# A change to a kernel

A Trainium2 kernel in raw Bass. Each change is traced through the code before it is run; then its result is given, and at the end why.

## The inputs

The reference program's inputs, by name, type and shape:

~~~text
L0_attn_hidden_states: float32 [1, 1024, 256]
L0_attn_Wq: float32 [256, 256]
L0_attn_Wk: float32 [256, 64]
L0_attn_Wv: float32 [256, 64]
L0_attn_Wo: float32 [256, 256]
L0_ffn_gate_w: float32 [60, 256]
L0_ffn_shared_gate_w: float32 [1, 256]
L0_ffn_w13: float32 [60, 352, 256]
L0_ffn_w2: float32 [60, 256, 176]
L0_ffn_se_gate_up_w: float32 [1408, 256]
L0_ffn_se_down_w: float32 [256, 704]
L0_c: float32 [1, 256]
L0_wmod: float32 [256, 1536]
~~~

## The kernel

This version passes the check below. Parts that the changes do not touch are left out, as marked.

~~~python
import concourse.bass as bass
from concourse import mybir
from contextlib import ExitStack
def adaln_layer(nc, x_in, cos_in, sin_in, c_in, wmod_in, wqkv_in, wo_in, wr_in, segu_in, sedn_in,
                w13_in, w2_in, xdisp, ychoice, out):
    f32, bf16, i32, u32 = mybir.dt.float32, mybir.dt.bfloat16, mybir.dt.int32, mybir.dt.uint32
    ALU, ACT, AX = mybir.AluOpType, mybir.ActivationFunctionType, mybir.AxisListType
    S, D = x_in.shape
    P = 128
    NT, NC = S // P, D // P
    HD, NH, NG = 16, 16, 4
    HP = 32
    Q_PARTS, K_PARTS = "hhhmml", "hmlhmh"
    SR = 6 * HD
    SM = SR + 2
    QKV = (NH + 2 * NG) * HD
    NE, TOPK = 60, 4
    I13 = w13_in.shape[2] // NC
    I = I13 // 2
    IC = I // 2
    ISH = segu_in.shape[1] // 2
    SHH = ISH // 2
    NSC = (ISH + P - 1) // P
    SLAST = ISH - (NSC - 1) * P
    MAXOV = (S * TOPK) // P - 1
    EPS = 1e-5
    RING = 10
    LAPS = NE // RING
    BUFS = 5
    U = 2 * NG
    LEAD = NT + 1
    STEPS = U * NT
    Q_FILL, O_FILL = [4 * LEAD], []
    fills = 4 * LEAD + 2
    for n in range(STEPS):
        half = 2 * (n + LEAD < STEPS)
        fills += half
        if n % NT == 2 and n > NT:
            fills += 1
            O_FILL.append(fills)
        if n % NT == NT - 1 and n < STEPS - 1:
            fills += 2
            Q_FILL.append(fills)
        fills += half
    EARLY = NT - 1
    AT_BANK, WO_BANK, H2_BANK = (4, 5, 5, 7), (7, 4, 4, 5), (5, 7, 7, 4)
    NB = xdisp.shape[0] // P
    POOL_TILES = (2, 5)
    RW = D + 1
    N_EMPTY = BUFS + 1
    ctx = ExitStack()
    with ctx:
        def sb(name, shape, dt=f32):
            return ctx.enter_context(nc.sbuf_tensor(name, shape, dt))
        def ps(name, shape):
            return ctx.enter_context(nc.psum_tensor(name, shape, f32))
        def sem(name):
            return ctx.enter_context(nc.semaphore(name))
        x = sb("x", [P, NT, D])
        xh = sb("xh", [P, NT, RW])
        hT = sb("hT", [P, NC, S])
        qkv = sb("qkv", [P, NT, QKV])
        QS = sb("QS", [P, NT, NH, SR], bf16)
        QT = sb("QT", [P, NH, S], bf16)
        KT = sb("KT", [P, NG, S], bf16)
        MS = sb("MS", [P, 2, 4, 4, 2], bf16)
        negm = sb("negm", [P, 2, 4, 4])
        SC = sb("SC", [P, 2048])
        VA = sb("VA", [P, NT, NG, HP])
        QSf = QS[:, :, :, :].rearrange("p t h c -> p (t h c)").bitcast(f32)
        PT = [QSf[:, 2048 * b:2048 * b + 2048].rearrange("p (j q) -> p j q", j=4) for b in range(3)]
        OT = sb("OT", [P, 512])
        MOD = sb("MOD", [P, 6, D])
        modc = sb("modc", [P, 6, NC])
        wide = sb("wide", [P, NC * 6 * D])
        wqkv = sb("wqkv", [P, NC, QKV])
        wo = sb("wo", [P, NC, D])
        wr = sb("wr", [P, NC, NE + 1])
        segu = sb("segu", [P, NC, 2 * ISH])
# ... lines 80 to 85 left out
        upper = sb("upper", [P, P], bf16)
        onesb = sb("onesb", [P, P], bf16)
        cosr = sb("cosr", [P, NT, 4])
        sinr = sb("sinr", [P, NT, 4])
        ccol = sb("ccol", [P, 4, NC])
        stats = sb("stats", [P, NT, 6])
        mv = sb("mv", [P, NT, 2])
        veps = sb("veps", [P, NT])
        mhalf = sb("mhalf", [P, NT])
        rstd = sb("rstd", [P, NT])
        mx = sb("mx", [P, 2, 4, 4, 2])
        rsum = sb("rsum", [P, 2, 4, 4])
        iota_i = sb("iota_i", [P, NE], i32)
        iotaf = sb("iotaf", [P, NE])
        place_i = sb("place_i", [P, TOPK, NT], u32)
        spare_i = sb("spare_i", [P, BUFS], u32)
        zero = sb("zero", [P, 2], u32)
        yplace = sb("yplace", [P, BUFS], u32)
        top = sb("top", [P, NT, 8])
        topi = sb("topi", [P, NT, 8], u32)
        topf = sb("topf", [P, NT, 8])
        sgate = sb("sgate", [P, 2, NT])
        slotk = sb("slotk", [P, NT * TOPK])
        sloti = sb("sloti", [P, NT * TOPK], u32)
        novi = sb("novi", [1, 1], i32)
        ovei = sb("ovei", [1, MAXOV + 1], i32)
        KS = SC[:, :].bitcast(bf16)[:, 0:NT * NG * (SM + 2)].rearrange("p (t g c) -> p t g c", t=NT, g=NG)
        crep = SC[:, 1600:1600 + NC * P].rearrange("p (c n) -> p c n", c=NC)
        rt = xh[:, :, :].rearrange("p t n -> p (t n)")[:, 0:16 * (NH + NG) * 4].rearrange("p (k t n) -> p k t n", k=4, t=4)
        small = wqkv[:, :, :].rearrange("p c n -> p (c n)")
        empty = SC[:, 0:BUFS * RW].rearrange("p (b n) -> p b n", b=BUFS)
        grid = NT * NE
        probs = SC[:, 0:grid].rearrange("p (t e) -> p t e", t=NT)
        slot = SC[:, grid:2 * grid].rearrange("p (t e) -> p t e", t=NT)
        mask = SC[:, :].bitcast(bf16)[:, 4 * grid:5 * grid].rearrange("p (t e) -> p t e", t=NT)
        gt = SC[:, 3 * grid:3 * grid + NE * (NT - 1)].rearrange("p (e k) -> p e k", e=NE)
        gtmp = OT[:, 0:2 * D].rearrange("p (k n) -> p k n", k=2)
        wog = wide[:, 0:NC * D].rearrange("p (c n) -> p c n", c=NC)
        AT = qkv[:, :, :].rearrange("p t n -> p (t n)")[:, 0:NT * D].rearrange("p (t n) -> p t n", t=NT)
        QTf = QT[:, :, :].rearrange("p h s -> p (h s)").bitcast(f32)
        SH = QTf[:, 0:NT * D].rearrange("p (t n) -> p t n", t=NT)
        OH = QTf[:, 2048:2048 + NT * TOPK * NE].rearrange("p (t k e) -> p t k e", t=NT, k=TOPK)
        PR = QTf[:, 4096:4096 + NT * TOPK * NE].rearrange("p (t k e) -> p t k e", t=NT, k=TOPK)
        h2T = QTf[:, 6144:6144 + NC * S].rearrange("p (c s) -> p c s", c=NC)
        rows3 = lambda v: v.rearrange("p (t n) -> p t n", t=NT)
        XC = [xh, rows3(QSf[:, 0:NT * RW]), rows3(QSf[:, NT * RW:2 * NT * RW]),
              rows3(qkv[:, :, :].rearrange("p t n -> p (t n)")[:, 0:NT * RW])]
        at = [0]
        def carve(rows, width, n):
            at[0] += width * n
            return [QSf[0:rows, at[0] - width * (n - b):at[0] - width * (n - b) + width] for b in range(n)]
        XG, YS, XGT = carve(P, RW, BUFS), carve(P, D, BUFS), carve(P, D, 2)
        SL, HS, HST = carve(P, I, 2), carve(P, I, 2), carve(IC, 2 * P, 2)
        wmod = wide[:, :].rearrange("p (c n) -> p c n", c=NC)
        shg = wide[:, 0:ISH]
        shh = [wide[:, ISH * (1 + b):ISH * (2 + b)] for b in range(2)]
        shT = wide[:, 3 * ISH:3 * ISH + NSC * P].rearrange("p (c n) -> p c n", c=NSC)
        ringf = w13[:, :, :].rearrange("p r n -> p (r n)")
        KTf = KT[:, :, :].rearrange("p h s -> p (h s)").bitcast(f32)
        YG = [v[:, TOPK * D * b:TOPK * D * (b + 1)].rearrange("p (k n) -> p k n", k=TOPK)
              for v, b in [(ringf, b) for b in range(NT - 2)] + [(KTf, 0), (KTf, 1)]]
        EP = [ps(f"EP{p}", [P, 2, 512]) for p in range(2)]
        M2 = ps("M2", [P, 2, 512])
        PV = ps("PV", [P, 512])
        M3 = ps("M3", [P, 512])
        BANK = [EP[0][:, 0], EP[0][:, 1], EP[1][:, 0], EP[1][:, 1], M2[:, 0], M2[:, 1], PV[:, :], M3[:, :]]
        MR = [BANK[4], BANK[5], BANK[7]]
        ld_x, ld_c, ld_rope, ld_mod = [sem("ld_x0"), sem("ld_x1")], sem("ld_c"), sem("ld_rope"), [sem("ld_mod0"), sem("ld_mod1")]
        ld_qkv, ld_wo, ld_wr, ld_sh = sem("ld_qkv"), sem("ld_wo"), sem("ld_wr"), sem("ld_sh")
        ld_w = [sem(f"ld_w{r}") for r in range(RING // 2)]
        empty_st, empty_ok = sem("empty_st"), sem("empty_ok")
        s_place, s_placed, s_xc, m_place = sem("s_place"), sem("s_placed"), sem("s_xc"), sem("m_place")
        s_ident, s_const, s_iota, s_pad, s_rstd, s_va, s_ks = (sem(n) for n in ("s_ident", "s_const", "s_iota", "s_pad", "s_rstd", "s_va", "s_ks"))
        s_ec, s_crep, s_mod, s_modev, s_modc, s_mod1 = (sem(n) for n in ("s_ec", "s_crep", "s_mod", "s_modev", "s_modc", "s_mod1"))
        s_var, s_h, s_tr, s_trev = (sem(n) for n in ("s_var", "s_h", "s_tr", "s_trev"))
        s_qkv, s_qkvev, s_rope, s_split, s_qz, s_qs, s_qa = (sem(n) for n in ("s_qkv", "s_qkvev", "s_rope", "s_split", "s_qz", "s_qs", "s_qa"))
        s_qk, s_qkd, s_qkA, s_qkD = (sem(n) for n in ("s_qk", "s_qkd", "s_qkA", "s_qkD"))
        m_fill, m_free, a_free, s_negm = sem("m_fill"), sem("m_free"), sem("a_free"), sem("s_negm")
        e_fill, e_done, pv_step = sem("e_fill"), sem("e_done"), sem("pv_step")
        s_at, s_atev, s_wog, s_ao, s_x1 = (sem(n) for n in ("s_at", "s_atev", "s_wog", "s_ao", "s_x1"))
        s_var2, s_h2, s_tr2, s_tr2ev = (sem(n) for n in ("s_var2", "s_h2", "s_tr2", "s_tr2ev"))
        s_lg, s_ld, s_pe, s_mask, s_rank, s_cnt, s_slot, s_disp = (sem(n) for n in ("s_lg", "s_ld", "s_pe", "s_mask", "s_rank", "s_cnt", "s_slot", "s_disp"))
# ... lines 168 to 174 left out
        def q_unit(n):
            return divmod(n, 2)
        QK = [(0, True, 0), (0, False, 0), (0, False, 2), (0, True, 2)] + [(0, False, j) for j in range(4, NH, 2)] + \
             [(1, False, 0), (1, False, 2), (1, True, 2)] + [(1, False, j) for j in range(4, NH, 2)]
        QK_FIRST, QK_H1 = 4, 10
        QK_DVE = (1, True, 0)
        tt0, tt1 = slice(0, NT // 2), slice(NT // 2, NT)
        q0, q1 = (qkv[:, tt, 0:NH * HD].rearrange("p t (h d) -> p t h d", d=HD) for tt in (tt0, tt1))
        def q0_part(c, i=None):
            o = HD * (Q_PARTS.index(c) if i is None else i)
            return QS[:, tt0, :, o:o + HD]
        def q1_part(c):
            return QS[:, tt1, :, HD * Q_PARTS.index(c):HD * Q_PARTS.index(c) + HD]
        def qk_evac(item, bank):
            h, is_k, j = item
            rows = SM if is_k else SR
            return ((KT if is_k else QT)[0:rows, j:j + 2, 512 * h:512 * h + 512],
                    bank[0:rows, :].bitcast(bf16).rearrange("p (j s) -> p j s", j=2))
        @block.sync
        def _(sp):
# ... lines 195 to 204 left out
            sp.dma_start(wmod[:, :, 2 * D:6 * D], wm[:, :, 2 * D:6 * D]).then_inc(ld_mod[1], 16)
            sp.dma_start(wo[:, :, :], wo_in.rearrange("(c p) n -> p c n", p=P)).then_inc(ld_wo, 16)
            sp.dma_start(wr[:, :, :], wr_in.rearrange("(c p) n -> p c n", p=P)).then_inc(ld_wr, 16)
            sp.dma_start(segu[:, :, :], segu_in.rearrange("(c p) n -> p c n", p=P)).then_inc(ld_sh, 16)
# ... lines 209 to 211 left out
            def load_pair(e, k):
                sp.dma_start(w13[:, k:k + 2, :], w13_in[bass.ds(e, 2), :, :].rearrange("e p n -> p e n")).then_inc(ld_w[k // 2], 16)
                sp.dma_start(w2[:, k:k + 2, :], w2_in[bass.ds(e, 2), :, :].rearrange("e p n -> p e n")).then_inc(ld_w[k // 2], 16)
# ... lines 215 to 218 left out
            for b in range(BUFS):
                sp.dma_start(xdisp[0:full * P, :].rearrange("(a b p) n -> b p a n", b=BUFS, p=P)[b],
                             empty[:, b, :].unsqueeze(1).to_broadcast([P, full // BUFS, RW])).then_inc(empty_st, 16)
            sp.dma_start(xdisp[full * P:, :].rearrange("(b p) n -> p b n", p=P), empty[:, 0:NB - full, :]).then_inc(empty_st, 16)
            def load_rows(e, b):
                sp.dma_start(XG[b], xdisp[bass.ds(e * P, P), :]).then_inc(xg_ld[b], 16)
            def expert(e, k, weights, rows):
                if weights and k % 2 == 0:
                    sp.wait_ge(m_y, e - 2)
                    load_pair(e + 6, (k + 6) % RING)
                if rows:
                    sp.wait_ge(m_xt, e + 1)
                    sp.wait_ge(m_place, e + 1)
                    load_rows(e + BUFS, k % BUFS)
            def overflow_weights(b, done):
                x = sp.value_load(ovei[0:1, bass.ds(b, 1)], min_val=0, max_val=NE - 1)
                sp.dma_start(w13[:, 0, :], w13_in[bass.ds(x, 1), :, :].rearrange("e p n -> p (e n)")).then_inc(done, 16)
                sp.dma_start(w2[:, 0, :], w2_in[bass.ds(x, 1), :, :].rearrange("e p n -> p (e n)")).then_inc(done, 16)
# ... lines 237 to 271 left out
        def _(pool):
# ... lines 273 to 312 left out
            for h in range(2):
# ... lines 314 to 316 left out
                pool.wait_ge(s_tr2, 2 * h + 2)
                pool.tensor_tensor(xh[:, tt, 0:D], xh[:, tt, 0:D], MOD[:, 4:5, :].to_broadcast([P, 4, D]), ALU.mult).then_inc(s_xm, 1)
                pool.wait_ge(s_xm, 2 * h + 1)
                pool.tensor_tensor(xh[:, tt, 0:D], xh[:, tt, 0:D], MOD[:, 3:4, :].to_broadcast([P, 4, D]), ALU.add).then_inc(s_xm, 1)
            pool.wait_ge(s_at, NT // 2)
            for k in range(TOPK):
# ... lines 323 to 328 left out
            for t in range(NT):
                if t == 2:
                    pool.wait_ge(s_slot, 2)
                for k in range(TOPK):
                    i = t * TOPK + k
                    pool.indirect_dma_start(out=xdisp, out_offset=bass.IndirectOffsetOnAxis(ap=sloti[:, i:i + 1], axis=0),
                                            in_=XC[k][:, t, :], in_offset=None).then_inc(s_disp, 16)
            pool.wait_ge(s_sh, EARLY)
            pool.tensor_tensor(x[:, 0:EARLY, :], x[:, 0:EARLY, :], SH[:, 0:EARLY, :], ALU.add).then_inc(s_base, 1)
            def send(e, b, ld, n, sent):
                pool.wait_ge(ld, n)
                if sent is not None:
                    pool.wait_ge(y_st[b], sent)
                pool.tensor_tensor(yplace[:, b:b + 1], XG[b][:, D:RW].bitcast(u32), zero[:, 0:1], ALU.add).then_inc(m_place, 1)
                pool.wait_ge(m_place, e + 1)
                pool.wait_ge(m_yev, e + 1)
                pool.tensor_tensor(zero[:, 1:2], zero[:, 0:1], zero[:, 0:1], ALU.add)
                pool.indirect_dma_start(out=ychoice, out_offset=bass.IndirectOffsetOnAxis(ap=yplace[:, b:b + 1], axis=0),
                                        in_=YS[b], in_offset=None).then_inc(y_st[b], 16)
            for e in range(BUFS):
                send(e, e, xg_ld[e], 16, None)
            with pool.Fori(1, NE // BUFS) as o:
                for b in range(BUFS):
# ... lines 352 to 358 left out
            for n, t in enumerate(POOL_TILES):
                pool.wait_ge(s_weighted, TOPK * (n + 1))
                for k in range(TOPK):
                    ins = pool.tensor_tensor(x[:, t, :], x[:, t, :], YG[t][:, k, :], ALU.add)
                    if k < TOPK - 1:
                        ins.then_inc(s_acc, 1)
# ... lines 365 to 367 left out
        def _(act):
            act.wait_ge(ld_c, 16)
            nc.scalar.activation(ccol[:, 1, :], ccol[:, 0, :], ACT.Exp, scale=-1.0).then_inc(s_ec, 1)
            def modulated(dst, bank, tp, k):
                for c in range(NC):
                    ins = nc.scalar.activation(dst[:, c, 256 * tp:256 * tp + 256].rearrange("p (t n) -> p t n", t=2),
                                               bank.rearrange("p (t c n) -> p t c n", t=2, c=NC)[:, :, c, :], ACT.Identity,
                                               scale=modc[:, k + 1, c:c + 1], bias=modc[:, k, c:c + 1])
                return ins
            act.wait_ge(s_modc, 1)
            def rows_T1(tp):
                act.wait_ge(s_tr, tp + 1)
                modulated(hT, BANK[3 + tp], tp, 0).then_inc(s_trev, 1)
# ... lines 381 to 386 left out
                act.wait_ge(s_qkv, t + 1)
                nc.scalar.activation(qkv[:, t, :], BANK[(7 + t) % 8][:, 0:QKV], ACT.Copy).then_inc(s_qkvev, 1)
                if t == 5:
                    act.wait_ge(s_rope, 1)
                    nc.scalar.activation(q0_part("h"), q0, ACT.Copy).then_inc(s_qz, 1)
                if t == 6:
                    act.wait_ge(s_qz, 1)
                    nc.scalar.activation(q0_part("h", 1), q0_part("h"), ACT.Copy)
            nc.scalar.activation(q0_part("h", 2), q0_part("h"), ACT.Copy)
            act.wait_ge(s_qz, 2)
            nc.scalar.activation(q0_part("m"), q0, ACT.Copy).then_inc(s_qz, 1)
            act.wait_ge(s_qz, 3)
            nc.scalar.activation(q0_part("m", 4), q0_part("m"), ACT.Copy).then_inc(s_qa, 1)
            act.wait_ge(s_mod, 2)
            for b in range(2):
                nc.scalar.activation(MOD[:, 2 + 2 * b:4 + 2 * b, :], BANK[4 + b].rearrange("p (b n) -> p b n", b=2), ACT.Copy).then_inc(s_modev, 1)
            nc.scalar.activation(modc[:, 3:5, :], BANK[3][:, 2 * NC:4 * NC].rearrange("p (k c) -> p k c", k=2), ACT.Copy).then_inc(s_modev, 1)
            def take_max(u):
                g, qh = q_unit(u)
                for i in range(2):
                    f = Q_FILL[u] - 1 + i
                    act.wait_ge(m_fill, f)
                    src = MR[(f - 1) % 3][SR:SM, :].bitcast(bf16).rearrange("p (j s) -> p j s", j=2)
                    nc.scalar.activation(QT[SR:SM, 4 * g + 2 * i:4 * g + 2 * i + 2, 512 * qh:512 * qh + 512], src, ACT.Copy).then_inc(a_free, 1)
            for n, item in enumerate(QK):
                if n == QK_FIRST - 1:
                    act.wait_ge(s_rope, 2)
                    nc.scalar.activation(q1_part("h"), q1, ACT.Copy).then_inc(s_qs, 1)
                if n == QK_FIRST:
                    act.wait_ge(s_qs, 2)
                    nc.scalar.activation(q1_part("m"), q1, ACT.Copy).then_inc(s_qs, 1)
                if n == QK_H1:
                    act.wait_ge(s_qs, 4)
                    for i in (1, 2, 4):
                        ins = nc.scalar.activation(QS[:, tt1, :, HD * i:HD * i + HD], q1_part(Q_PARTS[i]), ACT.Copy)
                    ins.then_inc(s_qa, 1)
                if n == len(QK) - 1:
                    take_max(0)
                act.wait_ge(s_qk, n + 1)
                dst, src = qk_evac(item, BANK[n % 4])
                nc.scalar.activation(dst, src, ACT.Copy).then_inc(s_qkA, 1)
            def attention_T(tp):
                act.wait_ge(s_at, tp + 1)
                for c in range(NC):
                    ins = nc.scalar.activation(hT[:, c, 256 * tp:256 * tp + 256].rearrange("p (t n) -> p t n", t=2),
                                               BANK[AT_BANK[tp]].rearrange("p (t c n) -> p t c n", t=2, c=NC)[:, :, c, :], ACT.Copy)
                ins.then_inc(s_trev, 1)
            def rows_T2(tp):
                act.wait_ge(s_tr2, tp + 1)
                modulated(h2T, BANK[H2_BANK[tp]], tp, 3).then_inc(s_tr2ev, 1)
            def row_copies(h):
                act.wait_ge(s_xm, 2 * h + 2)
                tt = slice(4 * h, 4 * h + 4)
                for k in range(1, TOPK):
                    ins = nc.scalar.activation(XC[k][:, tt, 0:D], xh[:, tt, 0:D], ACT.Copy)
                ins.then_inc(s_xc, 1)
            def router_exp(h):
                act.wait_ge(s_ld, h + 1)
                tt = slice(4 * h, 4 * h + 4)
                nc.scalar.activation(probs[:, tt, :], probs[:, tt, :], ACT.Exp).then_inc(s_pe, 1)
            for n in range(STEPS):
                for p in range(2):
                    if p == 1 and n % NT == 1 and n > NT:
                        u = n // NT - 1
                        act.wait_ge(pv_step, NT * (u + 1))
                        if u:
                            act.wait_ge(m_fill, O_FILL[u - 1])
                        nc.scalar.activation(OT[:, :], PV[:, :], ACT.Copy).then_inc(s_atev, 1)
                    if p == 1 and n % NT == NT - 1 and n < STEPS - 1:
                        take_max(n // NT + 1)
                    act.wait_ge(e_fill, 2 * n + p + 1)
                    if n >= 3 and p == 0:
                        act.wait_ge(pv_step, n - 2)
                    nc.scalar.activation(PT[n % 3][:, 2 * p:2 * p + 2, :], EP[p][:, :, :], ACT.Exp, scale=HD ** -0.5).then_inc(e_done, 1)
                if n == STEPS - 5:
                    attention_T(0)
                    attention_T(1)
            act.wait_ge(pv_step, STEPS)
            act.wait_ge(m_fill, O_FILL[U - 2])
            nc.scalar.activation(OT[:, :], PV[:, :], ACT.Copy).then_inc(s_atev, 1)
            act.wait_ge(s_mod1, 1)
            rows_T2(0)
            rows_T2(1)
# ... lines 470 to 479 left out
            def shared_evac(t):
                act.wait_ge(s_shtr, t + 1)
                if t:
                    act.wait_ge(s_dn, t)
                nc.scalar.activation(shT[:, 0:4, :], BANK[4].rearrange("p (c n) -> p c n", c=4), ACT.Copy)
                nc.scalar.activation(shT[:, 4, :], BANK[5][:, 0:P], ACT.Copy)
                nc.scalar.activation(shT[0:SLAST, 5, :], BANK[5][0:SLAST, P:2 * P], ACT.Copy).then_inc(s_shT, 1)
            def shared_silu(t):
                act.wait_ge(s_gate, t + 1)
                if t:
                    act.wait_ge(s_shh, t)
                nc.scalar.activation(shg.rearrange("p (a n) -> p a n", a=2), EP[0][:, :, 0:SHH], ACT.Silu).then_inc(s_silu, 1)
# ... lines 492 to 500 left out
            def silu(e, b, first=False):
                act.wait_ge(m_gu, e + 1)
                if not first:
                    act.wait_ge(m_h, e - 1)
                nc.scalar.activation(SL[b], BANK[b][:, 0:I], ACT.Silu).then_inc(m_silu, 1)
# ... lines 506 to 529 left out
        def _(dve):
            count = [0]
            def then(ins):
                count[0] += 1
                ins.then_inc(dv, 1)
                dve.wait_ge(dv, count[0])
            def statistics(h, var_sem):
                for t in range(4 * h, 4 * h + 4):
                    ins = nc.vector.bn_stats(stats[:, t, :], x[:, t, :])
                then(ins)
                for t in range(4 * h, 4 * h + 4):
                    ins = nc.vector.bn_aggr(mv[:, t, :], stats[:, t, :])
                then(ins)
                nc.vector.tensor_scalar(veps[:, 4 * h:4 * h + 4], mv[:, 4 * h:4 * h + 4, 1], EPS, None, ALU.add).then_inc(var_sem, 1)
            def normalise(h, done):
                for t in range(4 * h, 4 * h + 4):
                    ins = nc.vector.tensor_scalar(xh[:, t, 0:D], x[:, t, :], mv[:, t, 0:1], rstd[:, t:t + 1], ALU.subtract, ALU.mult)
                ins.then_inc(done, 1)
            dve.wait_ge(s_ec, 1)
            then(nc.vector.tensor_scalar(ccol[:, 2, :], ccol[:, 1, :], 1.0, None, ALU.add))
            then(nc.vector.reciprocal(ccol[:, 2, :], ccol[:, 2, :]))
            then(nc.vector.tensor_tensor(ccol[:, 3, :], ccol[:, 0, :], ccol[:, 2, :], ALU.mult))
            dve.wait_ge(s_const, 1)
            for c in range(NC):
                ins = nc.vector.tensor_scalar(crep[:, c, :], ones[:, :], ccol[:, 3, c:c + 1], None, ALU.mult)
            ins.then_inc(s_crep, 1)
            for h in range(2):
                dve.wait_ge(ld_x[h], 16)
                statistics(h, s_var)
            for h in range(2):
                dve.wait_ge(s_rstd, h + 1)
                normalise(h, s_h)
                if h == 0:
                    dve.wait_ge(s_mod, 1)
                    nc.vector.tensor_copy(modc[:, 0, :], BANK[0][:, 0:NC])
                    nc.vector.tensor_scalar(modc[:, 1, :], BANK[0][:, NC:2 * NC], 1.0, None, ALU.add).then_inc(s_modc, 1)
            dve.wait_ge(ld_rope, 32)
            dve.wait_ge(s_tr, NT // 2)
            for h in range(2):
# ... lines 569 to 571 left out
                a, b = pr[:, :, :, 0:4, 0], pr[:, :, :, 0:4, 1]
                cs = [w[:, tt, :].unsqueeze(2).to_broadcast([P, 4, NH + NG, 4]) for w in (cosr, sinr)]
                R = [rt[:, k].rearrange("p t (h i) -> p t h i", i=4) for k in range(4)]
                nc.vector.tensor_tensor(R[0], a, cs[0], ALU.mult)
                nc.vector.tensor_tensor(R[1], b, cs[1], ALU.mult)
                nc.vector.tensor_tensor(R[2], a, cs[1], ALU.mult)
                then(nc.vector.tensor_tensor(R[3], b, cs[0], ALU.mult))
                nc.vector.tensor_tensor(a, R[0], R[1], ALU.subtract)
                nc.vector.tensor_tensor(b, R[2], R[3], ALU.add).then_inc(s_rope, 1)
                dve.wait_ge(s_rope, h + 1)
                if h:
# ... lines 583 to 597 left out
            dve.wait_ge(s_qkd, 1)
            dst, src = qk_evac(QK_DVE, BANK[6])
            nc.vector.tensor_copy(dst, src).then_inc(s_qkD, 1)
            ring, taken = [0], [0]
            def take():
                ring[0] += 1
                taken[0] += 1
                dve.wait_ge(m_fill, ring[0])
                return MR[(ring[0] - 1) % 3]
            def row_max(k, heads):
                u, s = divmod(k, NT)
                for j in heads:
                    src = take()
                    nc.vector.reduce_max(mx[:, u % 2, s // 2, j, s % 2:s % 2 + 1], src, AX.X).then_inc(m_free, 1)
            def minus_max(u):
                dve.wait_ge(m_free, taken[0])
                m, part = negm[:, u % 2], MS[:, u % 2]
                then(nc.vector.tensor_reduce(out=m, in_=mx[:, u % 2], axis=AX.X, op=ALU.max, negate=True))
                then(nc.vector.tensor_copy(part[:, :, :, 0], m))
                nc.vector.tensor_tensor(part[:, :, :, 1], m, part[:, :, :, 0], ALU.subtract).then_inc(s_negm, 1)
            def take_output(u):
                g, qh = q_unit(u)
                bank = take()
                if u == U - 1:
                    bank = BANK[4]
                o = bank.rearrange("p (t j c) -> p t j c", t=4, j=4)
                then(nc.vector.reciprocal(rsum[:, u % 2], o[:, :, :, HD]))
                nc.vector.tensor_tensor(AT[:, 4 * qh:4 * qh + 4, 4 * HD * g:4 * HD * (g + 1)].rearrange("p t (j d) -> p t j d", j=4),
                                        o[:, :, :, 0:HD], rsum[:, u % 2].unsqueeze(3).to_broadcast([P, 4, 4, HD]), ALU.mult).then_inc(m_free, 1)
            for k in range(LEAD):
                row_max(k, (2, 3))
                if k == LEAD - 1:
                    ring[0] += 2
                row_max(k, (0, 1))
                if k % NT == NT - 1:
                    minus_max(k // NT)
            dve.wait_ge(s_modev, 3)
            nc.vector.tensor_scalar(MOD[:, 4, :], MOD[:, 4, :], 1.0, None, ALU.add)
            nc.vector.tensor_scalar(modc[:, 4, :], modc[:, 4, :], 1.0, None, ALU.add).then_inc(s_mod1, 1)
            for k in (2, 5):
                g0 = gtmp[:, 0, :]
                g1 = gtmp[:, 1, :]
                nc.vector.tensor_scalar(g0, MOD[:, k, :], 0.0, 2.0, ALU.is_ge, ALU.mult)
                then(nc.vector.scalar_tensor_tensor(out=g1, in0=MOD[:, k, :], scalar=-1.0, in1=MOD[:, k, :], op0=ALU.mult, op1=ALU.max))
                then(nc.vector.tensor_scalar(g1, g1, 0.25, None, ALU.max))
                then(nc.vector.scalar_tensor_tensor(out=MOD[:, k, :], in0=g0, scalar=-1.0, in1=g1, op0=ALU.add, op1=ALU.mult))
            dve.wait_ge(ld_wo, 16)
            nc.vector.tensor_tensor(wog[:, :, :], wo[:, :, :], MOD[:, 2:3, :].to_broadcast([P, NC, D]), ALU.mult).then_inc(s_wog, 1)
            for n in range(STEPS):
                k = n + LEAD
                if k < STEPS:
                    row_max(k, (2, 3))
                if n % NT == 2 and n > NT:
                    take_output(n // NT - 1)
                if n % NT == NT - 1 and n < STEPS - 1:
                    ring[0] += 2
                if k < STEPS:
                    row_max(k, (0, 1))
                    if k % NT == NT - 1:
                        minus_max(k // NT)
            def second_norm(h):
                for tp in (2 * h, 2 * h + 1):
                    dve.wait_ge(s_ao, tp + 1)
                    nc.vector.tensor_tensor(x[:, 2 * tp:2 * tp + 2, :], x[:, 2 * tp:2 * tp + 2, :],
                                            BANK[WO_BANK[tp]].rearrange("p (t n) -> p t n", t=2), ALU.add).then_inc(s_x1, 1)
                dve.wait_ge(s_x1, 2 * h + 2)
                statistics(h, s_var2)
                dve.wait_ge(s_rstd, h + 3)
                normalise(h, s_h2)
            def shared_mul(t):
                dve.wait_ge(s_silu, t + 1)
                dve.wait_ge(s_up, t + 1)
                if t >= 2:
                    dve.wait_ge(s_shtr, t - 1)
                nc.vector.tensor_tensor(shh[t % 2].rearrange("p (a n) -> p a n", a=2), shg.rearrange("p (a n) -> p a n", a=2),
                                        EP[1][:, :, 0:SHH], ALU.mult).then_inc(s_shh, 1)
            def shared_out(t):
                dve.wait_ge(s_dn, t + 1)
                nc.vector.scalar_tensor_tensor(out=SH[:, t, :], in0=BANK[6 + t % 2][:, 0:D], scalar=sgate[:, 0, t:t + 1],
                                               in1=MOD[:, 5, :], op0=ALU.mult, op1=ALU.mult).then_inc(s_sh, 1)
            lg = BANK[6][:, 0:NT * (NE + 1)].rearrange("p (t e) -> p t e", t=NT)
            sm = small
            mxl, sml = sm[:, 0:NT], sm[:, NT:2 * NT]
            def router(h):
                tt = slice(4 * h, 4 * h + 4)
                wide4 = lambda v: v[:, tt].unsqueeze(2).to_broadcast([P, 4, NE])
                dve.wait_ge(s_lg, h + 1)
                then(nc.vector.reduce_max(mxl[:, tt], lg[:, tt, 0:NE], AX.X))
# ... lines 686 to 689 left out
                then(nc.vector.reciprocal(sml[:, tt], sml[:, tt]))
                then(nc.vector.tensor_tensor(probs[:, tt, :], probs[:, tt, :], wide4(sml), ALU.mult))
                if h:
                    shared_mul(0)
                for t in range(4 * h, 4 * h + 4):
                    ins = nc.vector.max(top[:, t, :], probs[:, t, :])
                then(ins)
                for t in range(4 * h, 4 * h + 4):
# ... lines 698 to 700 left out
                for t in range(4 * h, 4 * h + 4):
                    ins = nc.vector.tensor_tensor(OH[:, t], iotaf[:, :].unsqueeze(1).to_broadcast([P, TOPK, NE]),
                                                  topf[:, t, 0:TOPK].unsqueeze(2).to_broadcast([P, TOPK, NE]), ALU.is_equal)
                then(ins)
                nc.vector.tensor_reduce(out=mask[:, tt, :], in_=OH[:, tt].rearrange("p t k e -> p t e k"), axis=AX.X, op=ALU.max).then_inc(s_mask, 1)
            dve.wait_ge(empty_st, 16 * N_EMPTY)
            dve.wait_ge(s_iota, 2)
# ... lines 708 to 711 left out
            router(1)
            then(nc.vector.tensor_scalar(sgate[:, 1, :], sgate[:, 0, :], 1.0, None, ALU.add))
            then(nc.vector.reciprocal(sgate[:, 0, :], sgate[:, 1, :]))
            shared_mul(1)
            cnt, nov, inc, off, base = (sm[:, 64 * (k + 1):64 * (k + 1) + NE] for k in range(5))
            thr = sm[:, 400:400 + NT - 1]
            nc.vector.tensor_scalar(thr, iotaf[:, 1:NT], float(P), None, ALU.mult)
            then(nc.vector.tensor_scalar(base, iotaf[:, :], float(P), None, ALU.mult))
            dve.wait_ge(s_rank, 1)
            rank = BANK[7][:, 0:NT * NE].rearrange("p (t e) -> p t e", t=NT)
            nc.vector.tensor_copy(cnt, BANK[6][:, 0:NE]).then_inc(s_cnt, 1)
            dve.wait_ge(s_cnt, 1)
            then(nc.vector.tensor_tensor(gt, cnt.unsqueeze(2).to_broadcast([P, NE, NT - 1]),
                                         thr.unsqueeze(1).to_broadcast([P, NE, NT - 1]), ALU.is_gt))
            then(nc.vector.reduce_sum(nov, gt, AX.X))
            then(nc.vector.tensor_tensor_scan(inc, ones[:, 0:NE], nov, 0.0, ALU.mult, ALU.add))
            then(nc.vector.tensor_tensor(off, inc, nov, ALU.subtract))
            then(nc.vector.tensor_scalar(off, off, float(P), float(P * (NE - 1)), ALU.mult, ALU.add))
            then(nc.vector.tensor_tensor(off, off, base, ALU.subtract))
            nc.vector.scalar_tensor_tensor(out=slot[:, :, :], in0=rank, scalar=float(P), in1=off.unsqueeze(1).to_broadcast([P, NT, NE]),
                                           op0=ALU.is_ge, op1=ALU.mult)
            then(nc.vector.tensor_tensor(probs[:, :, :], rank, base.unsqueeze(1).to_broadcast([P, NT, NE]), ALU.add))
            then(nc.vector.tensor_tensor(slot[:, :, :], slot[:, :, :], probs[:, :, :], ALU.add))
            for a, b in ((0, 2), (2, NT)):
                k = slice(TOPK * a, TOPK * b)
                then(nc.vector.tensor_tensor(PR[:, a:b], OH[:, a:b], slot[:, a:b, :].unsqueeze(2).to_broadcast([P, b - a, TOPK, NE]), ALU.mult))
                then(nc.vector.reduce_sum(slotk[:, k], PR[:, a:b].rearrange("p t k e -> p (t k) e"), AX.X))
                nc.vector.tensor_copy(sloti[:, k], slotk[:, k]).then_inc(s_slot, 1)
                if a == 0:
                    shared_mul(2)
                    shared_out(0)
            nc.vector.tensor_scalar(novi[0:1, 0:1], inc[0:1, NE - 1:NE], 1.0, None, ALU.max)
            ove = PR.rearrange("p t k e -> p (t k) e")[0:1, 0:MAXOV]
            then(nc.vector.tensor_tensor(ove, inc[0:1, :].unsqueeze(1).to_broadcast([1, MAXOV, NE]),
                                         iotaf[0:1, 0:MAXOV].unsqueeze(2).to_broadcast([1, MAXOV, NE]), ALU.is_le))
            then(nc.vector.reduce_sum(slotk[0:1, 0:MAXOV], ove, AX.X))
            nc.vector.tensor_scalar(ovei[0:1, 0:MAXOV], slotk[0:1, 0:MAXOV], float(NE - 1), None, ALU.min).then_inc(s_slot, 1)
            shared_out(1)
            for t in range(3, EARLY):
                shared_mul(t)
                shared_out(t - 1)
            def hidden_T(e1, b):
                dve.wait_ge(m_ht, e1)
                nc.vector.tensor_copy(HST[b], BANK[4 + b][0:IC, 0:2 * P]).then_inc(m_htev, 1)
            def rows_T(e1, b):
                dve.wait_ge(m_xt, e1)
                nc.vector.tensor_copy(XGT[b], BANK[2 + b][:, 0:D]).then_inc(m_xtev, 1)
            def hidden(e1, b):
                dve.wait_ge(m_silu, e1)
                nc.vector.tensor_tensor(HS[b], SL[b], BANK[b][:, I:2 * I], ALU.mult).then_inc(m_h, 1)
            def result(e, k, sent):
                dve.wait_ge(m_y, e + 1)
                if sent is not None:
                    dve.wait_ge(y_st[k % BUFS], sent)
                nc.vector.tensor_tensor(YS[k % BUFS], BANK[6 + k % 2][:, 0:D], MOD[:, 5, :], ALU.mult).then_inc(m_yev, 1)
            def expert(e, k, prev, nxt):
                if prev:
                    hidden_T(e, 1 - k % 2)
                if nxt:
                    rows_T(e + 2, 1 - k % 2)
                hidden(e + 1, k % 2)
# ... lines 773 to 775 left out
            for k in range(RING):
                expert(k, k, prev=k > 0, nxt=k > 0)
                if k >= 2:
                    result(k - 2, k - 2, 16 * ((k - 2) // BUFS) if k - 2 >= BUFS else None)
            with dve.Fori(1, LAPS - 1) as o:
                for k in range(RING):
# ... lines 782 to 797 left out
            def combine(tiles):
                for t in tiles:
                    dve.wait_ge(s_yg[t], 16)
                for k in range(TOPK):
                    for t in tiles:
                        ins = nc.vector.scalar_tensor_tensor(out=x[:, t, :], in0=YG[t][:, k, :], scalar=top[:, t, k:k + 1],
                                                             in1=x[:, t, :], op0=ALU.mult, op1=ALU.add)
                        if k == TOPK - 1:
                            ins.then_inc(s_fin, 1)
                    if k < TOPK - 1:
                        then(ins)
# ... lines 809 to 812 left out
            for t in range(EARLY, NT):
                shared_out(t)
                dve.wait_ge(s_sh, t + 1)
                then(nc.vector.tensor_tensor(x[:, t, :], x[:, t, :], SH[:, t, :], ALU.add))
            combine((3, 4))
            combine((6,))
            combine((7,))
        @block.tensor
        def _(pe):
            mm, tr = nc.tensor.matmul, nc.tensor.transpose
            I_ = ident[:, :]
            def transpose_tiles(src, bank, tp):
                for t in range(2):
                    for c in range(NC):
                        o = (t * NC + c) * P
                        ins = tr(bank[:, o:o + P], src[:, 2 * tp + t, c * P:(c + 1) * P], I_)
                return ins
            def mod_columns(k, bank):
                for m in range(2):
                    for d in range(NC):
                        for c in range(NC):
                            o = (k + m) * D + d * P
                            at = (2 * (k > 0) + m) * NC + d
                            ins = mm(bank[:, at:at + 1], wmod[:, c, o:o + P], ccol[:, 3, c:c + 1], start=c == 0, stop=c == NC - 1)
                return ins
# ... lines 838 to 841 left out
            def rows_T1(tp):
                pe.wait_ge(s_h, tp // 2 + 1)
                transpose_tiles(xh, BANK[3 + tp], tp).then_inc(s_tr, 1)
            rows_T1(0)
            rows_T1(1)
            pe.wait_ge(ld_qkv, 16)
            pe.wait_ge(s_modc, 1)
            for t in range(NT):
                if t == 2:
                    rows_T1(2)
                    rows_T1(3)
                pe.wait_ge(s_trev, max(t // 2 + 1, t - 3))
                for c in range(NC):
                    ins = mm(BANK[(7 + t) % 8][:, 0:QKV], hT[:, c, t * P:(t + 1) * P], wqkv[:, c, :], start=c == 0, stop=c == NC - 1)
# ... lines 856 to 862 left out
            def transpose_qk(item, bank, done):
                h, is_k, j = item
                b = bank.bitcast(bf16)
                for i in range(2):
                    for t in range(4):
                        src = (KS[:, 4 * h + t, j + i, 0:SM] if is_k else QS[:, 4 * h + t, j + i, :])
                        o = (4 * i + t) * P
                        ins = tr(b[0:SM if is_k else SR, o:o + P], src, identb[:, :])
                ins.then_inc(done, 1)
            def transpose_later(n):
                if n == QK_H1:
                    pe.wait_ge(s_qa, 2)
                pe.wait_ge(s_qkA, n - 3)
                transpose_qk(QK[n], BANK[n % 4], s_qk)
            pe.wait_ge(s_qkvev, NT)
            pe.wait_ge(s_ident, 3)
            pe.wait_ge(s_ks, 1)
            for n in range(QK_FIRST):
# ... lines 881 to 883 left out
                if n == 3:
                    pe.wait_ge(s_modev, 3)
                transpose_qk(QK[n], BANK[n], s_qk)
            pe.wait_ge(s_ks, 2)
            transpose_qk(QK_DVE, BANK[6], s_qkd)
# ... lines 889 to 891 left out
            def fill(taker):
                n = len(took)
                took.append(taker)
                if n >= 3:
                    pe.wait_ge(took[n - 3], took[:n - 2].count(took[n - 3]))
                return MR[n % 3]
            def scores_for_max(k, heads):
                u, s = divmod(k, NT)
                g, qh = q_unit(u)
                q0 = (4 * qh + s // 2) * P
                for j in heads:
                    mm(fill(m_free), QT[0:SR, 4 * g + j, q0:q0 + P], KT[0:SR, g, 512 * (s % 2):512 * (s % 2) + 512], start=True, stop=True).then_inc(m_fill, 1)
            def transpose_max(u):
                pe.wait_ge(s_negm, u + 1)
                for i in range(2):
                    b = fill(a_free).bitcast(bf16)
                    for j in range(2):
                        for t in range(4):
                            o = (4 * j + t) * P
                            ins = tr(b[SR:SM, o:o + P], MS[:, u % 2, t, 2 * i + j, :], identb[:, :])
                    ins.then_inc(m_fill, 1)
            def transpose_output(u):
                pe.wait_ge(s_atev, u + 1)
                b = fill(m_free)
                if u == U - 1:
                    b = BANK[4]
                for t in range(4):
                    ins = tr(b[:, t * P:(t + 1) * P], OT[:, t * P:(t + 1) * P], I_)
                ins.then_inc(m_fill, 1)
            def scores(n, p):
                u, tt = divmod(n, NT)
                g, qh = q_unit(u)
                if n:
                    pe.wait_ge(e_done, 2 * (n - 1) + p + 1)
                for i in range(2):
                    j = 2 * p + i
                    ins = mm(EP[p][:, i, :], KT[0:SM, g, tt * P:(tt + 1) * P], QT[0:SM, 4 * g + j, 512 * qh:512 * qh + 512], start=True, stop=True)
                ins.then_inc(e_fill, 1)
            def output(n):
                u, tt = divmod(n, NT)
                g, qh = q_unit(u)
                pe.wait_ge(e_done, 2 * n + 2)
                if tt == 0 and u:
                    pe.wait_ge(s_atev, u)
                for j in range(4):
                    ins = mm(PV[HP * j:HP * j + HP, :], VA[:, tt, g, :], PT[n % 3][:, j, :], start=tt == 0, stop=tt == NT - 1)
                ins.then_inc(pv_step, 1)
            def attention_T(tp):
                transpose_tiles(AT, BANK[AT_BANK[tp]], tp).then_inc(s_at, 1)
            def project(tp):
                pe.wait_ge(s_wog, 1)
                pe.wait_ge(s_trev, NT // 2 + tp + 1)
                for t in range(2):
                    for c in range(NC):
                        ins = mm(BANK[WO_BANK[tp]][:, t * D:(t + 1) * D], hT[:, c, (2 * tp + t) * P:(2 * tp + t + 1) * P],
                                 wog[:, c, :], start=c == 0, stop=c == NC - 1)
                ins.then_inc(s_ao, 1)
            def rows_T2(tp):
                pe.wait_ge(s_h2, tp // 2 + 1)
                transpose_tiles(xh, BANK[H2_BANK[tp]], tp).then_inc(s_tr2, 1)
            LATER = {0: (4, 5), 1: (6, 7), 2: (8, 9), 4: (10, 11), 5: (12, 13), 6: (14, 15), 7: (16, 17), 8: (18,)}
            for k in range(LEAD):
                if k == NT:
                    pe.wait_ge(s_qkA, QK_H1 + 2)
                scores_for_max(k, (2, 3))
                if k == LEAD - 1:
                    transpose_max(0)
                scores_for_max(k, (0, 1))
                for n in LATER.get(k, ()):
                    transpose_later(n)
            pe.wait_ge(s_qkA, len(QK))
            pe.wait_ge(s_va, 2)
            for n in range(STEPS):
                k = n + LEAD
                u = n // NT
                if n % NT == 0:
                    pe.wait_ge(a_free, 2 * u + 2)
                scores(n, 0)
                if k < STEPS:
                    scores_for_max(k, (2, 3))
                if n % NT == 2 and n > NT:
                    transpose_output(u - 1)
                if n % NT == NT - 1 and n < STEPS - 1:
                    transpose_max(u + 1)
                scores(n, 1)
                if k < STEPS:
                    scores_for_max(k, (0, 1))
                if n:
                    output(n - 1)
                if n == STEPS - 5:
                    pe.wait_ge(m_free, took.count(m_free))
                    attention_T(0)
                    attention_T(1)
                if n in (STEPS - 4, STEPS - 3):
                    project(n - STEPS + 4)
            rows_T2(0)
            rows_T2(1)
            output(STEPS - 1)
            transpose_output(U - 1)
            def logits(tiles):
                for t in tiles:
                    pe.wait_ge(s_tr2ev, t // 2 + 1)
                    for c in range(NC):
                        ins = mm(BANK[6][:, t * (NE + 1):(t + 1) * (NE + 1)], h2T[:, c, t * P:(t + 1) * P], wr[:, c, :],
                                 start=c == 0, stop=c == NC - 1)
                return ins
            def shared_half(t, part, a):
                for c in range(NC):
                    o = part * ISH + a * SHH
                    ins = mm(EP[part][:, a, 0:SHH], h2T[:, c, t * P:(t + 1) * P], segu[:, c, o:o + SHH], start=c == 0, stop=c == NC - 1)
                return ins
            def shared_in(t, part, done):
                if t:
                    pe.wait_ge(s_shh if part else s_silu, t)
                shared_half(t, part, 0)
                shared_half(t, part, 1).then_inc(done, 1)
# ... lines 1008 to 1024 left out
            def ranks():
                pe.wait_ge(s_mask, 2)
                for t in range(NT):
                    for s in range(t):
                        mm(BANK[7][:, t * NE:(t + 1) * NE], onesb[:, :], mask[:, s, :], start=s == 0, stop=False)
                    mm(BANK[7][:, t * NE:(t + 1) * NE], upper[:, :], mask[:, t, :], start=t == 0, stop=True)
                for t in range(NT):
                    ins = mm(BANK[6][:, 0:NE], onesb[:, :], mask[:, t, :], start=t == 0, stop=t == NT - 1)
                ins.then_inc(s_rank, 1)
            def shared_T(t):
                pe.wait_ge(s_shh, t + 1)
                if t:
                    pe.wait_ge(s_shT, t)
                for c in range(NSC):
                    w = P if c < NSC - 1 else SLAST
                    ins = tr(BANK[4 + c // 4][0:w, (c % 4) * P:(c % 4 + 1) * P], shh[t % 2][:, c * P:c * P + w], I_)
                ins.then_inc(s_shtr, 1)
            def shared_down(t):
                pe.wait_ge(s_shT, t + 1)
                if t >= 2:
                    pe.wait_ge(s_sh, t - 1)
                else:
                    pe.wait_ge((s_cnt, s_slot)[t], 1)
                for c in range(NSC):
                    w = P if c < NSC - 1 else SLAST
                    ins = mm(BANK[6 + t % 2][:, 0:D], shT[0:w, c, :], sedn[0:w, c, :], start=c == 0, stop=c == NSC - 1)
                ins.then_inc(s_dn, 1)
# ... lines 1052 to 1065 left out
            def rows(b, q, ld, n):
                pe.wait_ge(ld, n)
                for c in range(NC):
                    ins = tr(BANK[2 + b][:, c * P:(c + 1) * P], XG[q][:, c * P:(c + 1) * P], I_)
                ins.then_inc(m_xt, 1)
            def gate_up(e1, b, r):
                pe.wait_ge(m_xtev, e1)
                for c in range(NC):
                    ins = mm(BANK[b][:, 0:I13], XGT[b][:, c * P:(c + 1) * P], w13[:, r, c * I13:(c + 1) * I13], start=c == 0, stop=c == NC - 1)
                ins.then_inc(m_gu, 1)
            def hidden_T(e1, b):
                pe.wait_ge(m_h, e1)
                for c in range(2):
                    ins = tr(BANK[4 + b][0:IC, c * P:(c + 1) * P], HS[b][:, c * IC:(c + 1) * IC], I_)
                ins.then_inc(m_ht, 1)
            def down(e1, b, r):
                pe.wait_ge(m_htev, e1)
                for c in range(2):
                    ins = mm(BANK[6 + b][:, 0:D], HST[b][:, c * P:(c + 1) * P], w2[:, r, c * D:(c + 1) * D], start=c == 0, stop=c == 1)
                ins.then_inc(m_y, 1)
            def expert(e, k, loads, nxt, first=False):
# ... lines 1087 to 1090 left out
                if not (first and k == 0):
                    hidden_T(e, 1 - b)
                if nxt is not None:
                    q = (k + 1) % BUFS
                    rows(1 - b, q, xg_ld[q], nxt)
# ... lines 1096 to 1104 left out
            for k in range(RING):
                expert(k, k, 32, 16 * ((k + 1) // BUFS + 1) if k else None, first=True)
            with pe.Fori(1, LAPS - 1) as o:
                for k in range(RING):
                    expert(o * RING + k, k, o * 32 + 32, o * (16 * RING // BUFS) + 16 * ((k + 1) // BUFS + 1))
            for e in range(NE - RING, NE + 1):
                expert(e, e % RING, 32 * (e // RING + 1), 16 * ((e + 1) // BUFS + 1) if e < NE else None)
            hidden_T(NE + 1, 0)
            pe.wait_ge(m_yev, NE - 2)
# ... lines 1114 to 1135 left out
def kernel(**inputs):
# ... lines 1137 to 1140 left out
    S, D = a["attn_hidden_states"].shape[1:]
    P, NC = 128, D // 128
    E, I2, _ = a["ffn_w13"].shape
    I = I2 // 2
    half = 8
    inv = (np.float32(1.0) / np.float32(10000.0) ** (np.arange(0, half, 2, dtype=np.float32) / np.float32(half))).astype(np.float32)
    ang = np.arange(S, dtype=np.float32)[:, None] * inv[None, :]
    table = lambda f: np.ascontiguousarray(f(ang).astype(np.float32).reshape(S // P, P, half // 2).transpose(1, 0, 2))
    arrays = {
# ... lines 1150 to 1164 left out
    args = [nc.dram_tensor("in_" + k, v.shape, f32, kind="ExternalInput").ap() for k, v in arrays.items()]
    rows = (E + S * 4 // P - 1) * P
    tables = [nc.dram_tensor(k, shape, f32, kind="Internal").ap() for k, shape in
              (("xdisp", (rows, D + 1)), ("ychoice", (S * 4 + 5 * P, D)))]
    o = nc.dram_tensor("out", (S, D), f32, kind="ExternalOutput").ap()
# ... lines 1170 to 1173 left out
~~~

## The check

Each version is built for the chip and then run in the instruction-level simulator with its race detector on. The run must end, and the outputs must be finite and agree with the reference within bounds. A version can fail by a data race, a semaphore race, a deadlock, NaN or inf, wrong values, a read of memory that it has not written, or a refusal by the build. The simulator fills memory that was never written with NaN and refuses most reads of bytes that still belong to an earlier tile.

## Change 1, to the kernel above

~~~diff
--- before.py
+++ after.py
@@ -119,7 +119,7 @@
         slot = SC[:, grid:2 * grid].rearrange("p (t e) -> p t e", t=NT)
         mask = SC[:, :].bitcast(bf16)[:, 4 * grid:5 * grid].rearrange("p (t e) -> p t e", t=NT)
         gt = SC[:, 3 * grid:3 * grid + NE * (NT - 1)].rearrange("p (e k) -> p e k", e=NE)
-        gtmp = OT[:, 0:2 * D].rearrange("p (k n) -> p k n", k=2)
+        gtmp = xh[:, :, :].rearrange("p t n -> p (t n)")[:, 0:2 * D].rearrange("p (k n) -> p k n", k=2)
         wog = wide[:, 0:NC * D].rearrange("p (c n) -> p c n", c=NC)
         AT = qkv[:, :, :].rearrange("p t n -> p (t n)")[:, 0:NT * D].rearrange("p (t n) -> p t n", t=NT)
         QTf = QT[:, :, :].rearrange("p h s -> p (h s)").bitcast(f32)
@@ -420,11 +420,10 @@
                     for i in (1, 2, 4):
                         ins = nc.scalar.activation(QS[:, tt1, :, HD * i:HD * i + HD], q1_part(Q_PARTS[i]), ACT.Copy)
                     ins.then_inc(s_qa, 1)
-                if n == len(QK) - 1:
-                    take_max(0)
                 act.wait_ge(s_qk, n + 1)
                 dst, src = qk_evac(item, BANK[n % 4])
                 nc.scalar.activation(dst, src, ACT.Copy).then_inc(s_qkA, 1)
+            take_max(0)
             def attention_T(tp):
                 act.wait_ge(s_at, tp + 1)
                 for c in range(NC):
@@ -631,20 +630,21 @@
                 row_max(k, (0, 1))
                 if k % NT == NT - 1:
                     minus_max(k // NT)
-            dve.wait_ge(s_modev, 3)
-            nc.vector.tensor_scalar(MOD[:, 4, :], MOD[:, 4, :], 1.0, None, ALU.add)
-            nc.vector.tensor_scalar(modc[:, 4, :], modc[:, 4, :], 1.0, None, ALU.add).then_inc(s_mod1, 1)
-            for k in (2, 5):
-                g0 = gtmp[:, 0, :]
-                g1 = gtmp[:, 1, :]
-                nc.vector.tensor_scalar(g0, MOD[:, k, :], 0.0, 2.0, ALU.is_ge, ALU.mult)
-                then(nc.vector.scalar_tensor_tensor(out=g1, in0=MOD[:, k, :], scalar=-1.0, in1=MOD[:, k, :], op0=ALU.mult, op1=ALU.max))
-                then(nc.vector.tensor_scalar(g1, g1, 0.25, None, ALU.max))
-                then(nc.vector.scalar_tensor_tensor(out=MOD[:, k, :], in0=g0, scalar=-1.0, in1=g1, op0=ALU.add, op1=ALU.mult))
-            dve.wait_ge(ld_wo, 16)
-            nc.vector.tensor_tensor(wog[:, :, :], wo[:, :, :], MOD[:, 2:3, :].to_broadcast([P, NC, D]), ALU.mult).then_inc(s_wog, 1)
             for n in range(STEPS):
                 k = n + LEAD
+                if k == STEPS:
+                    dve.wait_ge(s_modev, 3)
+                    nc.vector.tensor_scalar(MOD[:, 4, :], MOD[:, 4, :], 1.0, None, ALU.add)
+                    nc.vector.tensor_scalar(modc[:, 4, :], modc[:, 4, :], 1.0, None, ALU.add).then_inc(s_mod1, 1)
+                    for k in (2, 5):
+                        g0 = gtmp[:, 0, :]
+                        g1 = gtmp[:, 1, :]
+                        nc.vector.tensor_scalar(g0, MOD[:, k, :], 0.0, 2.0, ALU.is_ge, ALU.mult)
+                        then(nc.vector.scalar_tensor_tensor(out=g1, in0=MOD[:, k, :], scalar=-1.0, in1=MOD[:, k, :], op0=ALU.mult, op1=ALU.max))
+                        then(nc.vector.tensor_scalar(g1, g1, 0.25, None, ALU.max))
+                        then(nc.vector.scalar_tensor_tensor(out=MOD[:, k, :], in0=g0, scalar=-1.0, in1=g1, op0=ALU.add, op1=ALU.mult))
+                    dve.wait_ge(ld_wo, 16)
+                    nc.vector.tensor_tensor(wog[:, :, :], wo[:, :, :], MOD[:, 2:3, :].to_broadcast([P, NC, D]), ALU.mult).then_inc(s_wog, 1)
                 if k < STEPS:
                     row_max(k, (2, 3))
                 if n % NT == 2 and n > NT:
@@ -949,7 +949,7 @@
             def rows_T2(tp):
                 pe.wait_ge(s_h2, tp // 2 + 1)
                 transpose_tiles(xh, BANK[H2_BANK[tp]], tp).then_inc(s_tr2, 1)
-            LATER = {0: (4, 5), 1: (6, 7), 2: (8, 9), 4: (10, 11), 5: (12, 13), 6: (14, 15), 7: (16, 17), 8: (18,)}
+            LATER = {0: (4, 5), 1: (6, 7), 2: (8, 9), 4: (10,), 5: (11, 12), 6: (13, 14, 15), 7: (16, 17, 18)}
             for k in range(LEAD):
                 if k == NT:
                     pe.wait_ge(s_qkA, QK_H1 + 2)
~~~

### Trace

1. The hunks in order:
- `gtmp` moves from `OT` to the first 2·D = 512 floats per partition of `xh`.
- ACT's `take_max(0)` moves from before the last `QK` evacuation to after the whole `QK` loop (`a_free`, `m_fill`, `QT[SR:SM]`).
- The DVE block that makes `MOD[:, 4]`, `modc[:, 4]`, `MOD[:, 2]`, `MOD[:, 5]` and `wog` moves from before the `STEPS` loop into it, under `if k == STEPS:`. Its waits on `s_modev` 3 and `ld_wo` 16 and its increments of `s_mod1` and `s_wog` go with it. The inner `for k in (2, 5)` comes along.
- PE's `LATER` table pulls the transposes `QK[10..18]` into k = 4..7.

2. Constants. `h2T` spans NC·S floats and `rows_T1` runs for four pairs, so NT = 8. `MR` has 3 banks. U = 2·NG = 8, LEAD = 9, STEPS = 64. `tensor_copy(modc[:, 0, :], BANK[0][:, 0:NC])` and `modulated`, with 256 columns per pair and two tiles of 128, give NC = 2 and D = 256.

3. `gtmp` in `xh`. The block now runs at n = 55. Earlier users of `xh` are DVE's `normalise(h, s_h)`, PE's `rows_T1` and the DVE scratch `rt`. The rope code waited on `s_tr` NT // 2, so PE has read `xh`, and DVE waits on `s_rope` behind its last reads of `rt`. The next writer is `normalise(h, s_h2)`, on DVE after the loop. Each `gtmp` read follows a `then`. The final instruction for k = 2 reads `g0` and is itself closed by `then` before k = 5 rewrites `g0`. The span also covers column D of tile 0. The printed lines do not show who fills that column, and lines 323 to 328, after `pool.wait_ge(s_at, NT // 2)`, are left out. No fault is shown here.

4. `take_max(0)` and `LATER`. Could ACT and PE wait on each other? ACT's item 18 needs `s_qk` 19, which PE issues at k = 7, before `transpose_max(0)` at k = 8. `transpose_later(18)` waits for `s_qkA` 15, which needs only `s_qk` 15. At k = 6, items 13, 14, 15 wait for `s_qkA` 10, 11, 12, all of which need earlier `s_qk` values. Item 10 still waits `s_qa` 2; ACT issues its part on reaching n = 10, before waiting for `s_qk` 11.
Then at k = 8 PE passes `pe.wait_ge(s_qkA, QK_H1 + 2)` = 12, covering items 10 and 11, the half-1 heads 0..3. `take_max(0)` waits `m_fill` 35 and 36, where `Q_FILL[0]` = 36: 34 score fills, then two transposes. PE's fills 37 and 38 wait on `took[33]` (`m_free`) and `took[34]` (`a_free`), and ACT supplies the second. It closes without a cycle.

5. The moved consumers. `s_wog` is awaited in `project` at n = 60, and `s_mod1` by ACT after the loop. Both are later in PE's and ACT's order than n = 55, and nothing DVE needs before n = 55 waits on them. `wide` is not touched by the printed attention lines. The delay alone is legal.

6. The loop variable. `k = n + LEAD` equals 64 at n = 55 only. There the code runs
`for k in (2, 5):`
in the same Python scope, so on leaving it k is 5, not 64. What do the following lines do with 5?
- `if k < STEPS: row_max(k, (2, 3))` is now true: two takes for k = 5.
- `n % NT == 2` is false, since 55 % 8 = 7.
- `n % NT == NT - 1 and n < STEPS - 1` is true: `ring[0] += 2`.
- `if k < STEPS: row_max(k, (0, 1))` is true again: two more takes. 5 % 8 is not 7, so no `minus_max`.
At n = 56, k is reassigned to 65, so the fault is confined to n = 55. In the earlier version the inner loop stood outside and k was reset at the start of each trip.

7. PE's side at n = 55. PE keeps its own k = 64, so `scores_for_max` is not called; it issues only `transpose_max(7)`. Fills before this: 4·64 = 256 scores, 14 for `transpose_max(0..6)`, 6 for `transpose_output(0..5)`, together 276. `transpose_max(7)` makes 277 and 278. After that PE issues just `transpose_output(6)` at n = 58 (279) and `transpose_output(7)` at the end (280). `m_fill` can never exceed 280.

8. DVE's side at n = 55. Its `ring[0]` before the trip is 276 too: 256 row takes, 6 outputs, 14 skipped.
- `row_max(5, (2, 3))` waits `m_fill` 277 and 278. PE supplies both, since `transpose_max(7)` needs `s_negm` 8, which `minus_max(7)` gave at n = 54 (k = 63). DVE therefore reduces the banks of the max transposes, `MR[0]` = BANK[4] and `MR[1]` = BANK[5], and adds two to `m_free`.
- `ring[0] += 2` gives 280.
- `row_max(5, (0, 1))` first does `dve.wait_ge(m_fill, 281)`.
No PE instruction ever makes 281. This wait is never met on any schedule.

9. Can anything raise `m_fill` otherwise? The printed increments are `scores_for_max`, `transpose_max` and `transpose_output`, all counted. DVE stays at n = 55, so `take_output(6)`, `second_norm`, the router and everything after do not run. PE goes on through the loop, but `rows_T2(0)` waits `s_h2` 1, which DVE would give, and stops. ACT then stops behind it, and the pool stops behind DVE.

10. Are there races on the way? DVE's two stray reads share BANK[4] and BANK[5] with ACT's `take_max(7)` reads; the Trainium skill's PSUM page counts two engines reading the same bank and quadrant at once as a collision. Whether the detector counts two reads is not shown. At n = 59 PE waits `m_free` 263 (279 fills less 16 for `a_free`); DVE had given 262 honest frees plus two stray ones, so the wait is met by the first stray increment. `attention_T(1)` then writes BANK[5], while the stray BANK[5] read is counted only by 264. On paper this pair is unordered. In time the stray read comes about four steps earlier, since ACT's Exp work paces PE from n = 55 to 59. So a race report is possible, while the hang is certain.

11. Would the stray reads hold NaN? They reread finite old scores plus finite bf16 pairs, and write `mx[:, 0, 2, 2:4, 1]`, no longer needed. Nothing fails there.

12. Weighing. The `LATER` and `take_max` hunks close, and the scratch move shows no fault in the printed lines. The shadowed k gives DVE four takes too many by count, ending in a wait for fill 281 out of 280. A deadlock is forecast, with an unordered PSUM read as the rival.

Verdict before the run: it deadlocks (chance of passing: 2 in 100).

### Result

The version failed with a data race.

~~~text
PsumBankConflict: PSUM bank conflict (core 0): DVE READ(M2) and the earlier Activation READ(M2) both use PSUM bank 4, partitions 96-127, and nothing orders them: the earlier instruction is Activation instruction #181 and engine DVE is only synchronized with Activation instructions through #178.
Prior Instruction I-1192 : ACT Activation wait:S[m_fill]>=277 out=[dt.bfloat16@QT_set+1585664:[[16384, 2], [1024, 2], [1, 512]]] in=[dt.bfloat16@M2_set+196608:[[2048, 2], [1, 1024]], 0, 1, 0] func=ActivationFunctionType.Copy  update:S[a_free]++1
Current Instruction I-2206 : DVE TensorReduce wait:S[m_fill]>=277 out=[dt.float32@mx_set+21:[[64, 128], [1, 1]]] in=[dt.float32@M2_set:[[1024, 128], [1, 512]]] op=AluOpType.max axis=AxisListType.X  update:S[m_free]++1
~~~

## Trying a fix

Steps 6, 8 and 10 found this: `k` is 5, so `row_max(5, (2, 3))` takes fill 277, and `mx_set+21` is tile 5, head 2. ACT #181 is `take_max(7)` reading BANK[4], also on 277. The outer `k` must survive, so the inner loop variable needs its own name.

~~~diff
--- before.py
+++ after.py
@@ -637,11 +637,11 @@
                     nc.vector.tensor_scalar(MOD[:, 4, :], MOD[:, 4, :], 1.0, None, ALU.add)
                     nc.vector.tensor_scalar(modc[:, 4, :], modc[:, 4, :], 1.0, None, ALU.add).then_inc(s_mod1, 1)
-                    for k in (2, 5):
+                    for m in (2, 5):
                         g0 = gtmp[:, 0, :]
                         g1 = gtmp[:, 1, :]
-                        nc.vector.tensor_scalar(g0, MOD[:, k, :], 0.0, 2.0, ALU.is_ge, ALU.mult)
-                        then(nc.vector.scalar_tensor_tensor(out=g1, in0=MOD[:, k, :], scalar=-1.0, in1=MOD[:, k, :], op0=ALU.mult, op1=ALU.max))
+                        nc.vector.tensor_scalar(g0, MOD[:, m, :], 0.0, 2.0, ALU.is_ge, ALU.mult)
+                        then(nc.vector.scalar_tensor_tensor(out=g1, in0=MOD[:, m, :], scalar=-1.0, in1=MOD[:, m, :], op0=ALU.mult, op1=ALU.max))
                         then(nc.vector.tensor_scalar(g1, g1, 0.25, None, ALU.max))
-                        then(nc.vector.scalar_tensor_tensor(out=MOD[:, k, :], in0=g0, scalar=-1.0, in1=g1, op0=ALU.add, op1=ALU.mult))
+                        then(nc.vector.scalar_tensor_tensor(out=MOD[:, m, :], in0=g0, scalar=-1.0, in1=g1, op0=ALU.add, op1=ALU.mult))
                     dve.wait_ge(ld_wo, 16)
                     nc.vector.tensor_tensor(wog[:, :, :], wo[:, :, :], MOD[:, 2:3, :].to_broadcast([P, NC, D]), ALU.mult).then_inc(s_wog, 1)
~~~

With `k` still 64 at n = 55, both `row_max` calls are skipped and only the two max transposes are passed over, so `ring[0]` goes from 276 to 278. `take_output(6)` then waits for 279 and the last output for 280, as PE issues them. No semaphore count changes. The risk left is `gtmp` in `xh` against left-out lines, likely ordered since the column fill follows `s_at` 4. A pass is likely. Chance of passing: 90 in 100.

The patched version passed the check.

The run confirms that keeping `k` at 64 closes the fault; it did not test the other hunks alone and was not on a chip. The patch cures the fault, adds no order and gives up nothing of the change. "No semaphore count changes" is false against the failing version: DVE's four stray takes go, with their `m_fill` waits and `m_free` increments, and its waits for the last two outputs fall from 283 and 284 to 279 and 280. "Tile 5" is also loose: by `mx[:, u % 2, s // 2, j, s % 2:s % 2 + 1]`, offset 21 is step `k` = 5, that is query tile 2, head 2, key half 1. That `gtmp` in `xh` is safe against the left-out lines was a guess, which the check did not contradict.

## Why change 1 failed

The deciding rule is from the Trainium skill's PSUM page: two engines on one bank and quadrant at once collide, reads against reads included. Before the change DVE kept off the banks of the max transposes, because `ring[0] += 2` skipped their fills and no `row_max` ran at n = 55.

A chip would be harmed: where the two reads overlap in time, the page measures error 1004 and wrong data, and by the code DVE would in any case then hang (not run).

The trace in hindsight. Steps 6 to 8 reach the cause with the right counts. The step that misled is 10: "Whether the detector counts two reads is not shown." The PSUM page it cites names read against read as a collision, and the result shows that the check reports it. The step treated that as doubtful, then spent itself on the later `attention_T(1)` write.

Step 12 therefore ranked the deadlock first, with the PSUM read "as the rival". Step 8 already held the order: the stray take of fill 277 stands ahead of the wait for 281 in DVE's own stream, and `take_max(7)` waits for the same fill with no semaphore between ACT and DVE. That pair is unordered on every schedule and is met before the hang. The hang stays a sound second outcome on paper (not run). The patched version has neither it nor the `attention_T(1)` exposure, since both come from the stray takes.

To carry over. When a block with its own loop moves inside another loop, check that its variable does not overwrite one tested afterwards. Where the slip makes an extra PSUM read, test that read for a bank and quadrant shared with another engine before ranking a later hang first.
